# A change to a kernel

A Trainium2 kernel in Tile for eight cores. Each change is traced through the code before it is run; then its result is given, and at the end why.

## The inputs

From the reference program:

~~~python
kernel_name = 'mk_macaron_d1_jaxref_r8_3406a5'
~~~

The reference program's inputs, by name, type and shape, before any split over the cores:

~~~text
L0_attn_x: bfloat16 [4, 512, 128]
L0_attn_Wq: bfloat16 [128, 1024]
L0_attn_Wk: bfloat16 [128, 1024]
L0_attn_Wv: bfloat16 [128, 1024]
L0_attn_Wo: bfloat16 [1024, 128]
L0_ffn_router_w: bfloat16 [128, 8]
L0_ffn_w1: bfloat16 [8, 128, 128]
L0_ffn_w2: bfloat16 [8, 128, 128]
L0_ffn_shared_gate_up: bfloat16 [128, 256]
L0_ffn_shared_down: bfloat16 [128, 128]
L0_ffn_shared_gate_w: bfloat16 [128, 1]
~~~

## The kernel

This version passes the check below.

~~~python
from contextlib import contextmanager
import concourse.bass as bass
import concourse.tile as tile
from concourse import mybir
from concourse.masks import make_identity
F32 = mybir.dt.float32
BF = mybir.dt.bfloat16
H = mybir.dt.float16
ALU = mybir.AluOpType
ACT = mybir.ActivationFunctionType
AX = mybir.AxisListType
BIG = 1.0e30
ORDER = """
pA.6.@m pA.0.@ST eA.6.#0 pQ.0.@ST eA.0.#1 pQ.2.@o eQ.0.#0 pV.0.1.@m eQ.2.#1 pA.2.@ST eV.0.1.#0 S.0.1.@S S.1.0.@S eA.2.#0 pB.0.@ST red.0.1
pQ.4.@m eB.0.#0 pV.3.0.@o eQ.4.#0 pV.2.0.@ST red.1.0 S.0.2.@S eV.3.0.#0 S.0.0.@S red.0.2 eV.2.0.#0 pB.1.@o pA.4.@ST red.0.0 eB.1.#0 pB.4.@m
eA.4.#0 S.1.3.@S S.1.1.@S eB.4.#0 red.1.3 pV.0.0.@ST pV.2.1.@ST red.1.1 eV.0.0.#0 S.5.3.@S eV.2.1.#0 pB.2.@o red.5.3 S.0.3.@S eB.2.#0
qk.0.0.@ST red.0.3 S.1.2.@S pQ.6.@o red.1.2 pV.1.1.@m eQ.6.#0 S.2.1.@S mmax.0 mmax.1 S.3.2.@S eV.1.1.#0 maxes.0 red.2.1 gneg.0.#1 pV.1.0.@o
dd.0 pV.3.1.@m red.3.2 S.2.3.@S alpha.0 eV.1.0.#0 qk.0.1.@ST maxes.1 red.2.3 S.2.2.@S gneg.1.#1 eV.3.1.#0 dd.1 gtr.0.@o red.2.2 S.3.3.@S
gev.0.#0 alpha.1 gtr.1.@m red.3.3 S.2.0.@S gev.1.#0 bias.0.0 red.2.0 S.5.2.@S pexp.0.0 bias.0.1 red.5.2 S.3.0.@S pB.6.@o pexp.0.1 red.3.0
S.3.1.@S qk.1.1.@ST maxes.2 red.3.1 S.5.0.@S eB.6.#0 gneg.2.#1 qk.1.0.@ST dd.2 bias.1.1 red.5.0 S.4.0.@S pexp.1.1 bias.1.0 maxes.3 red.4.0
S.4.3.@S gneg.3.#1 dd.3 rsum.0.0.@o.h1 red.4.3 pexp.1.0 S.7.2.@S gtr.3.@m red.7.2 rsum.0.1 gtr.2.@ST S.5.1.@S gev.2.#0 lscan.0 qk.2.0.@ST
lnl.0 red.5.1 S.4.1.@S bias.2.0 qk.2.1.@ST esub.0.#0 red.4.1 pexp.2.0 S.4.2.@S bias.2.1 red.4.2 S.6.0.@S gev.3.#0 qk.3.0.@ST wscan.0
pexp.2.1 maxes.4 S.6.3.@S red.6.0 gneg.4.#1 bias.3.0 dd.4 gtr.4.@m red.6.3 wexp.0 rsum.2.0.@o.h2 alpha.2 rsum.2.1 pexp.3.0 wbc.0.#0 gev.4.#1
S.6.1.@S S.7.0.@S lscan.2 maxes.5 qk.4.0.@ST red.6.1 gneg.5.#1 alpha.4 bias.4.0 lnl.2 dd.5 wtr.0.@o red.7.0 pexp.4.0 esub.2.#1 gtr.5.@m
qk.4.1.@ST wmul.0.0.#1 bias.4.1 gev.5.#0 S.6.2.@S S.7.3.@S pexp.4.1 qk.3.1.@ST bias.3.1 red.6.2 rsum.1.0.@m.h0 rsum.1.1 pexp.3.1 wscan.2
qk.5.0.@ST red.7.3 S.7.1.@S bias.5.0 wexp.2 wmul.0.1.#1 lscan.1 alpha.3 red.7.1 rsum.3.0.@o.h2 lnl.1 wbc.2.#0 pexp.5.0 rsum.3.1
rsum.4.0.@ST.h0 maxes.6 esub.1.#1 maxes.7 rsum.4.1 lscan.3 gneg.6.#1 wtr.2.@m gneg.7.#0 wscan.1 dd.6 lscan.4 gtr.7.@o wexp.1 gtr.6.@ST
wmul.2.0.#0 lnl.3 qk.5.1.@ST wbc.1.#0 gev.6.#0 bias.5.1 alpha.6 gev.7.#1 lnl.4 qk.6.1.@ST wmul.2.1.#0 pexp.5.1 bias.6.1 wtr.1.@o esub.4.#0
esub.3.#0 wscan.4 pv.2.@m wscan.3 alpha.5 wmul.1.0.#0 wexp.4 wexp.3 pexp.6.1 wbc.4.#0 qk.7.0.@ST oev.2.#1 bias.7.0 wbc.3.#0 wmul.1.1.#0
wtr.4.@m pexp.7.0 dd.7 qk.6.0.@ST wmul.4.0.#1 bias.6.0 wtr.3.@o pexp.6.0 qk.7.1.@ST bias.7.1 wmul.4.1.#1 wmul.3.0.#0 alpha.7 rsum.5.0.@m.h1
pexp.7.1 rsum.5.1 rsum.6.0.@ST.h0 lscan.5 rsum.6.1 wmul.3.1.#0 rsum.7.0.@m.h1 lnl.5 rsum.7.1 esub.5.#0 lscan.6 pv.1.@ST wscan.5 lscan.7
lnl.6 wexp.5 lnl.7 esub.6.#0 pv.4.@m wbc.5.#1 esub.7.#1 wscan.6 wscan.7 wexp.6 wtr.5.@o oev.4.#1 oev.1.#0 wbc.6.#0 pv.3.@ST wexp.7
wmul.5.0.#1 wbc.7.#0 wtr.6.@m oev.3.#0 pv.0.@ST wmul.5.1.#1 wmul.6.0.#1 pv.5.@ST oev.0.#0 wtr.7.@o oev.5.#0 wo.0.0.@S wo.4.0 wo.0.1.@S
wmul.6.1.#1 wmul.7.0 wo.4.1 wo.5.1 wo.3.0 wo.2.1 wo.5.0 wo.1.0 wo.2.0 pv.6.@m wmul.7.1 pv7.0.@ST oev.6.#0 pv7.1.@ST oev7.0.#1 wo.6.0 wo.7.0
oev7.1.#0 wo.6.1 wo.3.1 wo.1.1 wo.7.1
"""
def input_shard_spec():
    return {"L0_attn_x": (("core_a", "core_b"), None, None)}
def kernel(tc, ins, outs):
    nc = tc.nc
    out = outs[0]
    x_d = ins["L0_attn_x"]
    with (
        tc.tile_pool(name="const", bufs=1) as cp,
        tc.tile_pool(name="work", bufs=2) as wp,
        tc.tile_pool(name="psum", bufs=1, space=bass.MemoryType.PSUM) as pp,
    ):
        pid = nc.partition_id()
        half = pid & 1
        partner = (pid & 6) + (1 - half)
        x_sb = cp.tile([128, 4, 128], BF, name="x_sb")
        nc.sync.dma_start(out=x_sb[:], in_=x_d[0].rearrange("(p t) d -> p t d", p=128))
        rw = cp.tile([128, 9], BF, name="rw")
        nc.scalar.dma_start(out=rw[:, 0:8], in_=ins["L0_ffn_router_w"][:, :])
        nc.scalar.dma_start(out=rw[:, 8:9], in_=ins["L0_ffn_shared_gate_w"][:, :])
        w1 = cp.tile([128, 8, 128], BF, name="w1")
        nc.sync.dma_start(out=w1[:], in_=ins["L0_ffn_w1"].rearrange("e d f -> d e f"))
        sgu = cp.tile([128, 256], BF, name="sgu")
        nc.sync.dma_start(out=sgu[:], in_=ins["L0_ffn_shared_gate_up"][:, :])
        w2 = cp.tile([128, 8, 128], BF, name="w2")
        nc.sync.dma_start(out=w2[:], in_=ins["L0_ffn_w2"].rearrange("e f d -> f e d"))
        sd = cp.tile([128, 128], BF, name="sd")
        nc.sync.dma_start(out=sd[:], in_=ins["L0_ffn_shared_down"][:, :])
        wq = cp.tile([128, 1024], BF, name="wq")
        nc.sync.dma_start(out=wq[:], in_=ins["L0_attn_Wq"][:, :])
        wk = cp.tile([128, 1024], BF, name="wk")
        nc.sync.dma_start(out=wk[:], in_=ins["L0_attn_Wk"][:, :])
        wv = cp.tile([128, 1024], BF, name="wv")
        nc.sync.dma_start(out=wv[:], in_=ins["L0_attn_Wv"][:, :])
        wo = cp.tile([128, 8, 128], BF, name="wo")
        nc.sync.dma_start(out=wo[:], in_=ins["L0_attn_Wo"].rearrange("(p r) n -> r p n", r=128))
        nc.scalar.preload_act_table_set("natural_log_exp_and_others")
        ident = cp.tile([128, 128], H, name="ident")
        make_identity(nc, ident[:])
        indP = cp.tile([128, 8, 16], H, name="indP")
        nc.gpsimd.memset(indP[:], 0.0)
        for r0 in (0, 64):
            nc.gpsimd.tensor_copy(indP[r0:r0 + 8], ident[r0:r0 + 8, r0:r0 + 8].unsqueeze(2).to_broadcast([8, 8, 16]))
        NG = 32
        rst = cp.tile([128, NG], F32, name="rst")
        nc.vector.memset(rst[:], 0.0)
        nc.vector.memset(rst[:].rearrange("p (a j) -> p a j", j=8)[:, :, 0:1], -BIG)
        gna = cp.tile([128, 8, 2, 2, 64], H, name="gna")
        nc.gpsimd.memset(gna[:].bitcast(F32), 0.0)
        dda = cp.tile([128, 8, 2, 4, 8], F32, name="dda")
        nc.gpsimd.memset(dda[:, :, 0], -BIG)
        nc.gpsimd.memset(dda[:, :, 1], 0.0)
        gns = [gna[:, k] for k in range(8)]
        dds = [dda[:, k] for k in range(8)]
        msk = cp.tile([128, NG], F32, name="msk")
        nc.gpsimd.memset(msk[:], 1.0)
        nc.gpsimd.memset(msk[:].rearrange("p (a j) -> p a j", j=8)[:, :, 7:8], 0.0)
        last = {}
        region = [0, False]
        placed = {}
        def after(a, b):
            if region[1] and placed.get(id(b)) == region[0]:
                return
            tc.add_manual_dep(a.ins, b.ins.name, mybir.DependencyInfo(mybir.DependencyClass.NoSync, mybir.DependencyReason.DATA), reason="order")
        def place(i):
            placed[id(i)] = region[0] if region[1] else -1
            return i
        @contextmanager
        def in_order():
            region[0] += 1
            with tc.manual_schedule():
                region[1] = True
                yield
                region[1] = False
        def load_set(name):
            i = place(nc.scalar.preload_act_table_set(name))
            if "act" in last:
                after(i, last["act"])
            last["set"] = i
        def act(*a, **k):
            i = place(nc.scalar.activation(*a, **k))
            if "set" in last:
                after(i, last["set"])
            last["act"] = i
            return i
        def layernorm(xin, nm, produce=None):
            st = [wp.tile([128, 6], F32, name=f"st_{nm}", bufs=6) for _ in range(2)]
            one = nm != "c"
            mvb, lvb, rsb = ([wp.tile([128, 2, n], F32, name=f"{v}_{nm}", bufs=6) for _ in range(2)] for v, n in (("mv", 2), ("lv", 1), ("rs", 1)))
            mv, lv, rs = ([v[0 if one else t][:, t] for t in range(2)] for v in (mvb, lvb, rsb))
            xn = [wp.tile([128, 128], H, name=f"xn_{nm}", bufs=6) for _ in range(2)]
            xc = [wp.tile([128, 128], F32, name=f"xc_{nm}", bufs=6) for _ in range(2)]
            if produce is not None:
                for t in range(2):
                    produce(t)
            for t in range(2):
                nc.vector.bn_stats(out=st[t][:], in_=xin[t])
                if not one:
                    nc.vector.bn_aggr(out=mv[t], in_=st[t][:])
                    act(lv[t], mv[t][:, 1:2], ACT.Ln, bias=eps[:, 0:1])
                    act(rs[t], lv[t], ACT.Exp, scale=-0.5)
            if one:
                for t in range(2):
                    nc.vector.bn_aggr(out=mv[t], in_=st[t][:])
                act(lvb[0][:], mvb[0][:, :, 1:2], ACT.Ln, bias=eps[:, 0:1])
                act(rsb[0][:], lvb[0][:], ACT.Exp, scale=-0.5)
            if nm != "b":
                load_set("silu_and_others")
            for t in range(2):
                nc.vector.tensor_scalar(out=xc[t][:], in0=xin[t], scalar1=mv[t][:, 0:1], scalar2=None, op0=ALU.subtract)
            for t in range(2):
                nc.vector.tensor_scalar(out=xn[t][:], in0=xc[t][:], scalar1=rs[t], scalar2=None, op0=ALU.mult)
            if nm == "c":
                for t in range(2):
                    nc.gpsimd.tensor_scalar(out=x2[:, t], in0=xc[t][:], scalar1=mv[t][:, 0:1], scalar2=None, op0=ALU.add)
            xnT = wp.tile([128, 256], H, name=f"xnT_{nm}")
            ps = [pp.tile([128, 128], H, name=f"tp_{nm}", tag=tag) for tag in "mo"]
            for t in range(2):
                tr = nc.tensor.transpose(ps[t][:], xn[t][:], ident[:])
            if nm == "a":
                warmers(1, 256, "S", tr)
            for t in range(2):
                nc.vector.tensor_copy(xnT[:, t * 128:(t + 1) * 128], ps[t][:])
            return xnT
        def ffn(xnT, xin, xout, nm):
            mm = nc.tensor.matmul
            lgp = pp.tile([128, 2, 9], F32, name=f"lg_{nm}", tag="m")
            for t in range(2):
                mm(lgp[:, t, :], lhsT=xnT[:, t * 128:(t + 1) * 128], rhs=rw[:], start=True, stop=True)
            hs = [pp.tile([128, 256], F32, name=f"hs_{nm}", tag="S", bufs=2) for _ in range(2)]
            for k in range(2):
                mm(hs[k][:], lhsT=sgu[:, k * 128:(k + 1) * 128], rhs=xnT[:], start=True, stop=True)
            hh = {0: pp.tile([128, 2, 256], F32, name=f"h0_{nm}", tag="o")[:]}
            hh[4] = pp.tile([128, 2, 256], F32, name=f"h4_{nm}", tag="ST", bufs=2)[:]
            h26 = pp.tile([128, 4, 256], F32, name=f"h2_{nm}", tag="ST", bufs=2)
            hh[2], hh[6] = h26[:, 0:2], h26[:, 2:4]
            def up(e):
                for k in range(2):
                    mm(hh[e][:, k, :], lhsT=w1[:, e + k, :], rhs=xnT[:], start=True, stop=True)
            for e in (0, 2, 6, 4):
                up(e)
            ss = {e: wp.tile([128, 2, 256], H, name=f"ss_{nm}{e}") for e in (0, 2, 4)}
            ss[6], ss[7] = (wp.tile([128, 1, 256], H, name=f"ss_{nm}{e}") for e in (6, 7))
            sg = wp.tile([128, 256], H, name=f"sg_{nm}")
            act(sg[:], hs[0][:], ACT.Silu)
            m8 = wp.tile([128, 2, 8], F32, name=f"m8_{nm}")
            for t in range(2):
                nc.vector.max(out=m8[:, t, :], in_=lgp[:, t, 0:8])
            ex = wp.tile([128, 2, 9], F32, name=f"ex_{nm}")
            nc.vector.tensor_copy(ex[:, :, 8:9], lgp[:, :, 8:9])
            nc.vector.tensor_tensor(out=ex[:, :, 0:8], in0=m8[:], in1=m8[:, :, 0:1].to_broadcast([128, 2, 8]), op=ALU.subtract)
            th = wp.tile([128, 2, 9], F32, name=f"th_{nm}")
            act(th[:], ex[:], ACT.Tanh, scale=0.5)
            tk = wp.tile([128, 2, 2, 8], F32, name=f"tk_{nm}")
            nc.vector.tensor_tensor(out=tk[:], in0=lgp[:, :, 0:8].unsqueeze(2).to_broadcast([128, 2, 2, 8]), in1=m8[:, :, 0:2].unsqueeze(3).to_broadcast([128, 2, 2, 8]), op=ALU.is_ge)
            sg2 = wp.tile([128, 2, 8], F32, name=f"sg2_{nm}")
            nc.vector.scalar_tensor_tensor(out=sg2[:], in0=tk[:, :, 0], scalar=-2.0, in1=tk[:, :, 1], op0=ALU.mult, op1=ALU.add)
            cw = [wp.tile([128, 8], H, name=f"cw_{nm}{t}") for t in range(2)]
            for t in range(2):
                nc.vector.scalar_tensor_tensor(out=cw[t][:], in0=sg2[:, t, :], scalar=th[:, t, 1:2], in1=tk[:, t, 1], op0=ALU.mult, op1=ALU.add)
            pl = nc.gpsimd
            dn = wp.tile([128, 2, 8], F32, name=f"dn_{nm}")
            pl.tensor_scalar(out=dn[:], in0=th[:, :, 0:8], scalar1=-1.0, scalar2=1.0, op0=ALU.mult, op1=ALU.add)
            up1 = wp.tile([128, 2, 8], F32, name=f"up1_{nm}")
            pl.tensor_scalar(out=up1[:], in0=th[:, :, 0:8], scalar1=2.0, scalar2=2.0, op0=ALU.mult, op1=ALU.add)
            rd = wp.tile([128, 2, 8], F32, name=f"rd_{nm}")
            act(ss[0][:], hh[0], ACT.Silu)
            act(ss[2][:], hh[2], ACT.Silu)
            act(ss[4][:], hh[4], ACT.Silu)
            for e in (6, 7):
                act(ss[e][:], hh[6][:, e - 6:e - 5], ACT.Silu)
            su = wp.tile([128, 1, 256], H, name=f"su_{nm}")
            hcs = {8: su}
            nc.vector.tensor_tensor(out=su[:, 0], in0=sg[:], in1=hs[1][:], op=ALU.mult)
            nc.vector.reciprocal(rd[:], dn[:])
            sw = wp.tile([128, 2, 1], F32, name=f"sw_{nm}")
            pl.tensor_scalar(out=sw[:], in0=th[:, :, 8:9], scalar1=0.25, scalar2=0.25, op0=ALU.mult, op1=ALU.add)
            pl.tensor_tensor(out=up1[:], in0=up1[:], in1=rd[:], op=ALU.mult)
            for w in (4, 2, 1):
                pl.tensor_tensor(out=up1[:, :, 0:w], in0=up1[:, :, 0:w], in1=up1[:, :, w:2 * w], op=ALU.add)
            den = wp.tile([128, 2, 1], F32, name=f"den_{nm}")
            pl.tensor_tensor(out=den[:], in0=up1[:, :, 0:1], in1=dn[:, :, 1:2], op=ALU.mult)
            def bcast(e, n, cb):
                for t in range(2):
                    for k in range(n):
                        nc.tensor.transpose(cb[:, k, t * 128:(t + 1) * 128], cw[t][:, e + k:e + k + 1].to_broadcast([128, 128]), ident[:])
            def weigh(e, n, cb):
                hcs[e] = wp.tile([128, n, 256], H, name=f"hc_{nm}{e}")
                nc.vector.tensor_tensor(out=hcs[e][:], in0=ss[e][:], in1=cb, op=ALU.mult)
            def down(e, n, acc):
                for k in range(n):
                    for t in range(2):
                        w = w2[:, e + k, :] if e < 8 else sd[:]
                        last["down"] = mm(acc[:, t, :], lhsT=hcs[e][:, k, t * 128:(t + 1) * 128], rhs=w, start=(e + k in (0, 8) and t == 0), stop=(e + k in (7, 8)), skip_group_check=True)
            def cbt(tag, bufs):
                return pp.tile([128, 2, 256], H, name=f"cb_{nm}", tag=tag, bufs=bufs)
            tmp = [wp.tile([128, 128], F32, name=f"tmp_{nm}{t}") for t in range(2)]
            cb0 = cbt("m", 1)
            bcast(0, 2, cb0)
            cb1 = cbt("S", 2)
            bcast(2, 2, cb1)
            weigh(0, 2, cb0[:])
            cb2 = cbt("S", 2)
            bcast(4, 2, cb2)
            weigh(2, 2, cb1[:])
            cb3 = cbt("o", 1)
            bcast(6, 2, cb3)
            ys = pp.tile([128, 2, 128], F32, name=f"ys_{nm}", tag="ST", bufs=2)
            for t in range(2):
                mm(ys[:, t], lhsT=su[:, 0, t * 128:(t + 1) * 128], rhs=sd[:], start=(t == 0), stop=(t == 1), skip_group_check=True)
            nc.scalar.activation(tmp[1][:], ys[:, 1], ACT.Copy, scale=sw[:, 1, :])
            if nm == "a":
                load_set("natural_log_exp_and_others")
            pl.tensor_tensor(out=tmp[1][:], in0=tmp[1][:], in1=xin[:, 1, :], op=ALU.add)
            y = pp.tile([128, 2, 128], F32, name=f"y_{nm}", tag="m")
            down(0, 2, y)
            weigh(4, 2, cb2[:])
            down(2, 2, y)
            weigh(6, 1, cb3[:, 0:1])
            weigh(7, 1, cb3[:, 1:2])
            down(4, 2, y)
            rec = wp.tile([128, 2], F32, name=f"rec_{nm}")
            nc.vector.reciprocal(rec[:], den[:, :, 0])
            down(6, 1, y)
            down(7, 1, y)
            nc.vector.scalar_tensor_tensor(out=tmp[0][:], in0=ys[:, 0], scalar=sw[:, 0, :], in1=xin[:, 0, :], op0=ALU.mult, op1=ALU.add)
            def finish(t):
                nc.vector.scalar_tensor_tensor(out=xout[:, t, :], in0=y[:, t, :], scalar=rec[:, t:t + 1], in1=tmp[t][:], op0=ALU.mult, op1=ALU.add)
            return finish
        eps = cp.tile([128, 1], F32, name="eps")
        nc.vector.memset(eps[:], 1e-5)
        idx = cp.tile([128, 4], H, name="idx")
        warm = cp.tile([128, 512], H, name="warm")
        nc.vector.memset(warm[:].bitcast(F32), 0.0)
        nc.vector.tensor_copy(idx[:, 0:1], warm[:, bass.ds(half, 1)])
        def warmers(n, w, tag, dep):
            for _ in range(n):
                wps = pp.tile([128, 512], F32, name="wps", tag=tag, bufs=2)
                w_i = nc.tensor.matmul(wps[:, 0:w], lhsT=warm[:, 0:128], rhs=warm[:, 0:w], start=True, stop=True)
                if dep is not None:
                    after(w_i, dep)
        wps = pp.tile([128, 512], F32, name="wps", tag="S", bufs=2)
        nc.tensor.matmul(wps[:, 0:256], lhsT=warm[:, 0:128], rhs=warm[:, bass.ds(half * 256, 256)], start=True, stop=True)
        warmers(4, 512, "S", None)
        warmers(1, 256, "S", None)
        xo = x_sb[:, bass.ds(half * 2, 2), :]
        xnT = layernorm([xo[:, t, :] for t in range(2)], "a")
        x1 = cp.tile([128, 2, 128], F32, name="x1")
        with in_order():
            finish1 = ffn(xnT, xo, x1, "a")
            warmers(12, 256, "S", None)
            x2T = layernorm([x1[:, t, :] for t in range(2)], "b", finish1)
        ind8 = cp.tile([128, 8], H, name="ind8")
        ind8f = cp.tile([128, 8], F32, name="ind8f")
        nc.vector.tensor_reduce(out=ind8f[:], in_=ident[:].rearrange("p (j i) -> p j i", i=16), axis=AX.X, op=ALU.add)
        nc.vector.tensor_copy(ind8[:], ind8f[:])
        x1p = cp.tile([128, 2, 2, 128], BF, name="x1p")
        nc.gpsimd.tensor_copy(x1p[:, 0], x1[:])
        nc.gpsimd.tensor_tensor(out=x1p[:, 1], in0=x1[:], in1=x1p[:, 0], op=ALU.subtract)
        xall = cp.tile([128, 8, 256], H, name="xall")
        with tc.collective(replica_groups=[list(range(8))], shared_outs=[xall[:]], sems=1) as cc:
            (recv,) = cc.sems
            inc = cc.remote_dma_broadcast_einops(xall[:], x2T[:], remote_sem=recv, repeat="R p f -> S p R f")
            cc.wait_inc(recv, inc, acquire=[xall[:]])
        QT = cp.tile([128, 8, 256], H, name="QT")
        KT = cp.tile([128, 8, 512], H, name="KT")
        V = cp.tile([128, 4, 16, 64], H, name="V")
        oT = cp.tile([128, 8, 256], H, name="oT")
        vec, sca, pool = nc.vector, nc.scalar, nc.gpsimd
        SPLIT = 2
        ts = {}
        BUFS = {"S": 2, "ST": 2, "m": 1, "o": 1}
        GROUP = {0: 1, 1: 1, 2: 2, 4: 2, 6: 2}
        def ptile(key, shape, dt, tag):
            if tag == "ST":
                big = pp.tile([128, 1024 if dt == F32 else 2048], dt, name="st", tag="ST", bufs=2)
                n = 1
                for d in shape[1:]:
                    n *= d
                t = big[:, 0:n]
                ts["big", key] = big
                if len(shape) == 3:
                    t = t.rearrange("p (a b) -> p a b", a=shape[1])
                elif len(shape) == 4:
                    t = t.rearrange("p (a b c) -> p a b c", a=shape[1], b=shape[2])
            else:
                t = pp.tile(shape, dt, name=f"ps_{tag}", tag=tag, bufs=BUFS[tag])[:]
            ts[key] = t
            return t
        def wtile(key, shape, dt, bufs=8):
            ts[key] = wp.tile(shape, dt, name=f"w_{key[0]}", bufs=bufs)
            return ts[key]
        def evac(out, in_, alt, scale=None):
            if alt:
                if scale is None:
                    vec.tensor_copy(out, in_)
                else:
                    vec.tensor_scalar(out=out, in0=in_, scalar1=scale, scalar2=None, op0=ALU.mult)
            elif scale is None:
                sca.copy(out, in_)
            else:
                sca.activation(out, in_, ACT.Copy, scale=scale)
        theirs = xall[:].rearrange("p r f -> p (r f)")
        def proj2(out, w, p, n, rhs):
            for i in range(n):
                nc.tensor.matmul(out[:, i, :], lhsT=w[:, (p + i) * 128:(p + i + 1) * 128], rhs=rhs, start=True, stop=True)
        def o_pA(p, _, tag, alt, heat):
            proj2(ptile(("A", p), [128, 2, 256], F32, tag), wk, p, 2, x2T[:])
        def o_eA(p, _, tag, alt, heat):
            evac(KT[:, p:p + 2, 0:256], ts["A", p], alt)
        def o_pB(p, _, tag, alt, heat):
            proj2(ptile(("B", p), [128, GROUP[p], 256], F32, tag), wk, p, GROUP[p], theirs[:, bass.ds(partner * 256, 256)])
        def o_eB(p, _, tag, alt, heat):
            evac(KT[:, p:p + GROUP[p], 256:512], ts["B", p], alt)
        def o_pQ(p, _, tag, alt, heat):
            proj2(ptile(("Q", p), [128, 2, 256], F32, tag), wq, p, 2, x2T[:])
        def o_eQ(p, _, tag, alt, heat):
            evac(QT[:, p:p + 2, :], ts["Q", p], alt, 0.125)
        def o_pV(kt, a, tag, alt, heat):
            v = ptile(("V", kt, a), [128, 512], F32, tag)
            lhsT = x2T[:, kt * 128:(kt + 1) * 128] if kt < 2 else theirs[:, bass.ds(partner * 256 + (kt - 2) * 128, 128)]
            nc.tensor.matmul(v, lhsT=lhsT, rhs=wv[:, a * 512:(a + 1) * 512], start=True, stop=True)
        def o_eV(kt, a, tag, alt, heat):
            evac(V[:, kt, 8 * a:8 * a + 8, :].rearrange("p h d -> p (h d)"), ts["V", kt, a], alt)
        def o_S(p, k, tag, alt, heat):
            qt, par = divmod(k, 2)
            rows = slice(par * 64, par * 64 + 64)
            s = ptile(("S", p, k), [128, 512], F32, tag)
            if p < SPLIT:
                for q in range(2):
                    nc.tensor.matmul(s[:, q * 256:(q + 1) * 256], lhsT=QT[rows, p, q * 128:(q + 1) * 128], rhs=KT[rows, p, qt * 256:(qt + 1) * 256], start=True, stop=True)
            else:
                nc.tensor.matmul(s, lhsT=QT[rows, p, qt * 128:(qt + 1) * 128], rhs=KT[rows, p, :], start=True, stop=True)
        def o_red(p, k, tag, alt, heat):
            for n in ("bm", "bo"):
                if (n, p) not in ts and (n == "bm" or p < SPLIT):
                    wtile((n, p), [128, 4, 8], F32)
            if p < SPLIT:
                o = ts["bm" if k < 2 else "bo", p][:].rearrange("p (q r) j -> p q r j", r=2)[:, :, k % 2, :]
                vec.tensor_reduce(out=o, in_=ts["S", p, k].rearrange("p (q t j i) -> p q j t i", q=2, j=8, i=16), axis=AX.XY, op=ALU.max)
            else:
                vec.tensor_reduce(out=ts["bm", p][:, k, :], in_=ts["S", p, k].rearrange("p (t j i) -> p j t i", j=8, i=16), axis=AX.XY, op=ALU.max)
        def o_mmax(p, _, tag, alt, heat):
            vec.tensor_tensor(out=ts["bm", p][:], in0=ts["bm", p][:], in1=ts["bo", p][:], op=ALU.max)
        def o_maxes(p, _, tag, alt, heat):
            m = wtile(("mx", p), [128, NG], F32)
            vec.tensor_tensor_scan(out=m[:], data0=rst[:], data1=ts["bm", p][:].rearrange("p a j -> p (a j)"), initial=-BIG, op0=ALU.add, op1=ALU.max)
        def gview(p):
            return gns[p].rearrange("p a b s -> p (a b) s")[:, :, 0:8], ts["mx", p][:].rearrange("p (a j) -> p a j", j=8)
        def o_gneg(p, _, tag, alt, heat):
            g, m3 = gview(p)
            (pool if alt else vec).tensor_scalar(out=g, in0=m3, scalar1=-1.0, scalar2=None, op0=ALU.mult)
        def o_dd(p, _, tag, alt, heat):
            g, m3 = gview(p)
            dd = dds[p]
            pool.tensor_tensor(out=dd[:, 0, :, 1:8], in0=g[:, :, 1:8], in1=g[:, :, 0:7], op=ALU.subtract)
            pool.tensor_tensor(out=dd[:, 1, :, 0:7], in0=m3[:, :, 0:7], in1=g[:, :, 1:8], op=ALU.add)
        def o_gtr(p, _, tag, alt, heat):
            gp = ptile(("gp", p), [128, 2, 128], H, tag)
            for qt in range(2):
                nc.tensor.transpose(gp[:, qt, :], gns[p][:, qt].rearrange("p b s -> p (b s)"), ident[:])
        def o_gev(p, _, tag, alt, heat):
            gT = wtile(("gT", p), [128, 256], H)
            evac(gT[:], ts["gp", p].rearrange("p a b -> p (a b)"), alt)
        def o_alpha(p, _, tag, alt, heat):
            al = wtile(("al", p), [128, NG], F32)
            act(al[:], dds[p][:, 0].rearrange("p a j -> p (a j)"), ACT.Exp)
        def o_qk(p, kk, tag, alt, heat):
            if ("PT", p) not in ts:
                wtile(("PT", p), [128, 2, 4, 256], H, bufs=8)
            st = ptile(("st", p, kk), [128, 2, 2, 256], F32, tag)
            for k1 in range(2):
                kt = 2 * kk + k1
                for par in range(2):
                    rows = slice(par * 64, par * 64 + 64)
                    nc.tensor.matmul(st[:, par, k1, :], lhsT=KT[rows, p, kt * 128:(kt + 1) * 128], rhs=QT[rows, p, :], start=(k1 == 0), stop=False, skip_group_check=True)
        def o_bias(p, kk, tag, alt, heat):
            for k1 in range(2):
                for par in range(2):
                    rows = slice(par * 64, par * 64 + 64)
                    nc.tensor.matmul(ts["st", p, kk][:, par, k1, :], lhsT=indP[rows].rearrange("p j i -> p (j i)"), rhs=ts["gT", p][rows, :], start=False, stop=True, skip_group_check=True)
        def o_pexp(p, kk, tag, alt, heat):
            act(ts["PT", p][:, :, 2 * kk:2 * kk + 2, :], ts["st", p, kk], ACT.Exp)
        def o_rsum(p, kk, tag, alt, heat):
            if kk == 0:
                ptile(("rp", p), [128, NG], F32, tag)
                if tag == "ST":
                    for _ in range(heat):
                        nc.tensor.matmul(ts["big", ("rp", p)][:, 512:1024], lhsT=warm[:, 0:128], rhs=warm[:], start=True, stop=True)
            for c in range(4):
                qt, par = divmod(c, 2)
                for kt in (2 * kk, 2 * kk + 1):
                    nc.tensor.matmul(ts["rp", p][:, c * 8:c * 8 + 8], lhsT=ts["PT", p][:, par, kt, qt * 128:(qt + 1) * 128], rhs=ind8[:], start=(kt == 0 and c == 0), stop=(kt == 3), skip_group_check=True)
        def o_lscan(p, _, tag, alt, heat):
            l = wtile(("l", p), [128, NG], F32)
            vec.tensor_tensor_scan(out=l[:], data0=ts["al", p][:], data1=ts["rp", p], initial=0.0, op0=ALU.mult, op1=ALU.add)
        def o_lnl(p, _, tag, alt, heat):
            ln = wtile(("ln", p), [128, NG], F32)
            act(ln[:], ts["l", p][:], ACT.Ln)
        def o_esub(p, _, tag, alt, heat):
            e = wtile(("e", p), [128, NG], F32)
            (pool if alt else vec).tensor_tensor(out=e[:], in0=dds[p][:, 1].rearrange("p a j -> p (a j)"), in1=ts["ln", p][:], op=ALU.subtract)
        def o_wscan(p, _, tag, alt, heat):
            lw = wtile(("lw", p), [128, NG], F32)
            vec.tensor_tensor_scan(out=lw[:, ::-1], data0=msk[:, ::-1], data1=ts["e", p][:, ::-1], initial=0.0, op0=ALU.mult, op1=ALU.add)
        def o_wexp(p, _, tag, alt, heat):
            w = wtile(("w", p), [128, NG], H)
            act(w[:], ts["lw", p][:], ACT.Exp)
        def o_wbc(p, _, tag, alt, heat):
            w16 = wtile(("w16", p), [128, 4, 128], H)
            (vec if alt else pool).tensor_copy(w16[:].rearrange("p a (j i) -> p (a j) i", i=16), ts["w", p][:].unsqueeze(2).to_broadcast([128, NG, 16]))
        def o_wtr(p, _, tag, alt, heat):
            W = ptile(("W", p), [128, 2, 256], H, tag)
            for c in range(4):
                qt, par = divmod(c, 2)
                nc.tensor.transpose(W[:, par, qt * 128:(qt + 1) * 128], ts["w16", p][:, c, :], ident[:])
        def o_wcp(p, _, tag, alt, heat):
            w = wtile(("Ws", p), [128, 2, 256], H)
            sca.copy(w[:].rearrange("p a b -> p (a b)"), ts["W", p].rearrange("p a b -> p (a b)"))
        def o_wmul(p, i, tag, alt, heat):
            PT, W = ts["PT", p], ts["W", p]
            if ("Ws", p) in ts:
                par, kk = divmod(i, 2)
                v = PT[:, par, 2 * kk:2 * kk + 2]
                pool.tensor_tensor(out=v, in0=v, in1=ts["Ws", p][:, par, :].unsqueeze(1).to_broadcast([128, 2, 256]), op=ALU.mult)
            elif alt:
                if i == 0:
                    vec.tensor_tensor(out=PT[:], in0=PT[:], in1=W.unsqueeze(2).to_broadcast([128, 2, 4, 256]), op=ALU.mult)
            elif p < 7:
                vec.tensor_tensor(out=PT[:, i], in0=PT[:, i], in1=W[:, i, :].unsqueeze(1).to_broadcast([128, 4, 256]), op=ALU.mult)
            else:
                q = slice(i * 128, i * 128 + 128)
                vec.tensor_tensor(out=PT[:, :, :, q], in0=PT[:, :, :, q], in1=W[:, :, q].unsqueeze(2).to_broadcast([128, 2, 4, 128]), op=ALU.mult)
        def pv_mm(o, p, q):
            for kt in range(4):
                for par in range(2):
                    nc.tensor.matmul(o[par * 64:par * 64 + 64, :], lhsT=V[:, kt, 2 * p + par, :], rhs=ts["PT", p][:, par, kt, q], start=(kt == 0), stop=(kt == 3))
        def o_pv(p, _, tag, alt, heat):
            pv_mm(ptile(("op", p), [128, 256], F32, tag), p, slice(0, 256))
        def o_oev(p, _, tag, alt, heat):
            evac(oT[:, p, :], ts["op", p], alt)
        def o_pv7(q, _, tag, alt, heat):
            pv_mm(ptile(("op7", q), [128, 128], F32, tag), 7, slice(q * 128, q * 128 + 128))
        def o_oev7(q, _, tag, alt, heat):
            evac(oT[:, 7, q * 128:(q + 1) * 128], ts["op7", q], alt)
        def o_wo(p, qt, tag, alt, heat):
            first = ("ap", qt) not in ts
            if first:
                ptile(("ap", qt), [128, 128], F32, tag or "S")
                ts["wo", qt] = 0
                for k in range(2):
                    nc.tensor.matmul(ts["ap", qt], lhsT=ident[:], rhs=x1p[:, k, qt, :], start=(k == 0), stop=False, skip_group_check=True)
            ts["wo", qt] += 1
            last["wo"] = nc.tensor.matmul(ts["ap", qt], lhsT=oT[:, p, qt * 128:(qt + 1) * 128], rhs=wo[:, p, :], start=False, stop=(ts["wo", qt] == 8), skip_group_check=True)
        table = {k[2:]: f for k, f in list(locals().items()) if k.startswith("o_")}
        order = in_order()
        order.__enter__()
        for word in ORDER.split():
            f = word.split(".")
            ids = [int(v) for v in f[1:] if v.isdigit()] + [0]
            opt = {v[0]: v[1:] for v in f[1:] if not v.isdigit()}
            table[f[0]](ids[0], ids[1], opt.get("@"), int(opt.get("#", 0)), int(opt.get("h", 0)))
        order.__exit__(None, None, None)
        x2 = cp.tile([128, 2, 128], F32, name="x2")
        with in_order():
            warmers(9, 256, "ST", None)
            x3T = layernorm([ts["ap", t] for t in range(2)], "c")
        mine = cp.tile([128, 2, 128], BF, name="mine")
        with in_order():
            finish3 = ffn(x3T, x2[:], mine, "c")
            for t in range(2):
                finish3(t)
        every = cp.tile([128, 8, 256], BF, name="every")
        flat = mine[:].rearrange("p t d -> p (t d)")
        full = out.rearrange("b (p h t) d -> p b h (t d)", p=128, h=2)
        with tc.collective(replica_groups=[list(range(8))], shared_outs=[every[:]], sems=4) as cc:
            parts = [slice(32 * k, 32 * k + 32) for k in range(4)]
            incs = [cc.remote_dma_broadcast_einops(every[q], flat[q], remote_sem=sem, repeat="R p f -> S p R f") for q, sem in zip(parts, cc.sems)]
            for q, sem, inc in zip(parts, cc.sems, incs):
                cc.wait_inc(sem, inc, acquire=[every[q]])
        for q, eng in zip(parts, (nc.sync, nc.scalar) * 2):
            eng.dma_start(out=full[q], in_=every[q].rearrange("p (b h) f -> p b h f", h=2))
~~~

## The check

Each version is built for the chip and then run in the instruction-level simulator with its race detector on. The run must end, and the outputs must be finite and agree with the reference within bounds. A version can fail by a data race, a semaphore race, a deadlock, NaN or inf, wrong values, a read of memory that it has not written, or a refusal by the build. The simulator fills memory that was never written with NaN and refuses most reads of bytes that still belong to an earlier tile. Tile gives a tile its slot at its first write; tiles of one tag take their slots in the order in which the code first writes them, while other ready work may be reordered; a deadlock over slots is found when the kernel is built.

## Change 1, to the kernel above

~~~diff
--- before.py
+++ after.py
@@ -153,41 +153,42 @@
             for t in range(2):
                 tr = nc.tensor.transpose(ps[t][:], xn[t][:], ident[:])
             if nm == "a":
-                warmers(1, 256, "S", tr)
+                warmers(1, 256, "S", None)
             for t in range(2):
                 nc.vector.tensor_copy(xnT[:, t * 128:(t + 1) * 128], ps[t][:])
             return xnT
         def ffn(xnT, xin, xout, nm):
             mm = nc.tensor.matmul
-            lgp = pp.tile([128, 2, 9], F32, name=f"lg_{nm}", tag="m")
-            for t in range(2):
-                mm(lgp[:, t, :], lhsT=xnT[:, t * 128:(t + 1) * 128], rhs=rw[:], start=True, stop=True)
+            lgp = [pp.tile([128, 9], F32, name=f"lg_{nm}", tag=tag, bufs=bufs) for tag, bufs in (("m", 1), ("ST", 2))]
+            for t in range(2):
+                mm(lgp[t][:], lhsT=xnT[:, t * 128:(t + 1) * 128], rhs=rw[:], start=True, stop=True)
             hs = [pp.tile([128, 256], F32, name=f"hs_{nm}", tag="S", bufs=2) for _ in range(2)]
             for k in range(2):
                 mm(hs[k][:], lhsT=sgu[:, k * 128:(k + 1) * 128], rhs=xnT[:], start=True, stop=True)
             hh = {0: pp.tile([128, 2, 256], F32, name=f"h0_{nm}", tag="o")[:]}
-            hh[4] = pp.tile([128, 2, 256], F32, name=f"h4_{nm}", tag="ST", bufs=2)[:]
-            h26 = pp.tile([128, 4, 256], F32, name=f"h2_{nm}", tag="ST", bufs=2)
-            hh[2], hh[6] = h26[:, 0:2], h26[:, 2:4]
+            h24 = pp.tile([128, 4, 256], F32, name=f"h2_{nm}", tag="ST", bufs=2)
+            hh[2], hh[4] = h24[:, 0:2], h24[:, 2:4]
+            hh[6] = pp.tile([128, 2, 256], F32, name=f"h6_{nm}", tag="ST", bufs=2)[:]
             def up(e):
                 for k in range(2):
                     mm(hh[e][:, k, :], lhsT=w1[:, e + k, :], rhs=xnT[:], start=True, stop=True)
-            for e in (0, 2, 6, 4):
+            for e in (0, 2, 4, 6):
                 up(e)
             ss = {e: wp.tile([128, 2, 256], H, name=f"ss_{nm}{e}") for e in (0, 2, 4)}
             ss[6], ss[7] = (wp.tile([128, 1, 256], H, name=f"ss_{nm}{e}") for e in (6, 7))
             sg = wp.tile([128, 256], H, name=f"sg_{nm}")
             act(sg[:], hs[0][:], ACT.Silu)
             m8 = wp.tile([128, 2, 8], F32, name=f"m8_{nm}")
-            for t in range(2):
-                nc.vector.max(out=m8[:, t, :], in_=lgp[:, t, 0:8])
             ex = wp.tile([128, 2, 9], F32, name=f"ex_{nm}")
-            nc.vector.tensor_copy(ex[:, :, 8:9], lgp[:, :, 8:9])
+            for t in range(2):
+                nc.vector.max(out=m8[:, t, :], in_=lgp[t][:, 0:8])
+                nc.vector.tensor_copy(ex[:, t, 8:9], lgp[t][:, 8:9])
             nc.vector.tensor_tensor(out=ex[:, :, 0:8], in0=m8[:], in1=m8[:, :, 0:1].to_broadcast([128, 2, 8]), op=ALU.subtract)
             th = wp.tile([128, 2, 9], F32, name=f"th_{nm}")
             act(th[:], ex[:], ACT.Tanh, scale=0.5)
             tk = wp.tile([128, 2, 2, 8], F32, name=f"tk_{nm}")
-            nc.vector.tensor_tensor(out=tk[:], in0=lgp[:, :, 0:8].unsqueeze(2).to_broadcast([128, 2, 2, 8]), in1=m8[:, :, 0:2].unsqueeze(3).to_broadcast([128, 2, 2, 8]), op=ALU.is_ge)
+            for t in range(2):
+                nc.vector.tensor_tensor(out=tk[:, t], in0=lgp[t][:, 0:8].unsqueeze(1).to_broadcast([128, 2, 8]), in1=m8[:, t, 0:2].unsqueeze(2).to_broadcast([128, 2, 8]), op=ALU.is_ge)
             sg2 = wp.tile([128, 2, 8], F32, name=f"sg2_{nm}")
             nc.vector.scalar_tensor_tensor(out=sg2[:], in0=tk[:, :, 0], scalar=-2.0, in1=tk[:, :, 1], op0=ALU.mult, op1=ALU.add)
             cw = [wp.tile([128, 8], H, name=f"cw_{nm}{t}") for t in range(2)]
@@ -207,14 +208,8 @@
             su = wp.tile([128, 1, 256], H, name=f"su_{nm}")
             hcs = {8: su}
             nc.vector.tensor_tensor(out=su[:, 0], in0=sg[:], in1=hs[1][:], op=ALU.mult)
-            nc.vector.reciprocal(rd[:], dn[:])
             sw = wp.tile([128, 2, 1], F32, name=f"sw_{nm}")
             pl.tensor_scalar(out=sw[:], in0=th[:, :, 8:9], scalar1=0.25, scalar2=0.25, op0=ALU.mult, op1=ALU.add)
-            pl.tensor_tensor(out=up1[:], in0=up1[:], in1=rd[:], op=ALU.mult)
-            for w in (4, 2, 1):
-                pl.tensor_tensor(out=up1[:, :, 0:w], in0=up1[:, :, 0:w], in1=up1[:, :, w:2 * w], op=ALU.add)
-            den = wp.tile([128, 2, 1], F32, name=f"den_{nm}")
-            pl.tensor_tensor(out=den[:], in0=up1[:, :, 0:1], in1=dn[:, :, 1:2], op=ALU.mult)
             def bcast(e, n, cb):
                 for t in range(2):
                     for k in range(n):
@@ -222,11 +217,10 @@
             def weigh(e, n, cb):
                 hcs[e] = wp.tile([128, n, 256], H, name=f"hc_{nm}{e}")
                 nc.vector.tensor_tensor(out=hcs[e][:], in0=ss[e][:], in1=cb, op=ALU.mult)
-            def down(e, n, acc):
-                for k in range(n):
-                    for t in range(2):
-                        w = w2[:, e + k, :] if e < 8 else sd[:]
-                        last["down"] = mm(acc[:, t, :], lhsT=hcs[e][:, k, t * 128:(t + 1) * 128], rhs=w, start=(e + k in (0, 8) and t == 0), stop=(e + k in (7, 8)), skip_group_check=True)
+            def down(e, n):
+                for t in range(2):
+                    for k in range(e, e + n):
+                        last["down"] = mm(y[t][:], lhsT=hcs[e][:, k - e, t * 128:(t + 1) * 128], rhs=w2[:, k, :], start=(k == 0), stop=(k == 7))
             def cbt(tag, bufs):
                 return pp.tile([128, 2, 256], H, name=f"cb_{nm}", tag=tag, bufs=bufs)
             tmp = [wp.tile([128, 128], F32, name=f"tmp_{nm}{t}") for t in range(2)]
@@ -235,6 +229,12 @@
             cb1 = cbt("S", 2)
             bcast(2, 2, cb1)
             weigh(0, 2, cb0[:])
+            nc.vector.reciprocal(rd[:], dn[:])
+            pl.tensor_tensor(out=up1[:], in0=up1[:], in1=rd[:], op=ALU.mult)
+            for w in (4, 2, 1):
+                pl.tensor_tensor(out=up1[:, :, 0:w], in0=up1[:, :, 0:w], in1=up1[:, :, w:2 * w], op=ALU.add)
+            den = wp.tile([128, 2, 1], F32, name=f"den_{nm}")
+            pl.tensor_tensor(out=den[:], in0=up1[:, :, 0:1], in1=dn[:, :, 1:2], op=ALU.mult)
             cb2 = cbt("S", 2)
             bcast(4, 2, cb2)
             weigh(2, 2, cb1[:])
@@ -247,20 +247,20 @@
             if nm == "a":
                 load_set("natural_log_exp_and_others")
             pl.tensor_tensor(out=tmp[1][:], in0=tmp[1][:], in1=xin[:, 1, :], op=ALU.add)
-            y = pp.tile([128, 2, 128], F32, name=f"y_{nm}", tag="m")
-            down(0, 2, y)
+            y = [pp.tile([128, 128], F32, name=f"y_{nm}", tag=tag, bufs=bufs) for tag, bufs in (("m", 1), ("S", 2))]
+            down(0, 2)
             weigh(4, 2, cb2[:])
-            down(2, 2, y)
+            down(2, 2)
             weigh(6, 1, cb3[:, 0:1])
             weigh(7, 1, cb3[:, 1:2])
-            down(4, 2, y)
+            down(4, 2)
+            down(6, 1)
+            down(7, 1)
+            nc.vector.scalar_tensor_tensor(out=tmp[0][:], in0=ys[:, 0], scalar=sw[:, 0, :], in1=xin[:, 0, :], op0=ALU.mult, op1=ALU.add)
             rec = wp.tile([128, 2], F32, name=f"rec_{nm}")
             nc.vector.reciprocal(rec[:], den[:, :, 0])
-            down(6, 1, y)
-            down(7, 1, y)
-            nc.vector.scalar_tensor_tensor(out=tmp[0][:], in0=ys[:, 0], scalar=sw[:, 0, :], in1=xin[:, 0, :], op0=ALU.mult, op1=ALU.add)
             def finish(t):
-                nc.vector.scalar_tensor_tensor(out=xout[:, t, :], in0=y[:, t, :], scalar=rec[:, t:t + 1], in1=tmp[t][:], op0=ALU.mult, op1=ALU.add)
+                nc.vector.scalar_tensor_tensor(out=xout[:, t, :], in0=y[t][:], scalar=rec[:, t:t + 1], in1=tmp[t][:], op0=ALU.mult, op1=ALU.add)
             return finish
         eps = cp.tile([128, 1], F32, name="eps")
         nc.vector.memset(eps[:], 1e-5)
@@ -279,9 +279,9 @@
         warmers(4, 512, "S", None)
         warmers(1, 256, "S", None)
         xo = x_sb[:, bass.ds(half * 2, 2), :]
-        xnT = layernorm([xo[:, t, :] for t in range(2)], "a")
         x1 = cp.tile([128, 2, 128], F32, name="x1")
         with in_order():
+            xnT = layernorm([xo[:, t, :] for t in range(2)], "a")
             finish1 = ffn(xnT, xo, x1, "a")
             warmers(12, 256, "S", None)
             x2T = layernorm([x1[:, t, :] for t in range(2)], "b", finish1)
~~~

### Trace

1. Hunks in order.
   - (a) The warmer inside `layernorm` "a" drops its dependency on `tr`.
   - (b) `lgp` becomes two `[128, 9]` PSUM tiles, tags m and ST.
   - (c) `h24` (ST) holds experts 2-5 and `hh[6]` gets its own ST tile; the order of `up` is 0, 2, 4, 6.
   - (d) max, copy and is_ge run per `t`.
   - (e) `reciprocal(rd)` and the `up1`/`den` chain move after `weigh(0, ...)`.
   - (f) `down` loses `acc`, loops `t` outside `k`, and writes `y[t]`.
   - (g) `y` becomes two tiles, tags m and S; `rec` moves after `tmp[0]`.
   - (h) `finish` reads `y[t][:]`.
   - (i) `layernorm` "a" moves inside the first `in_order()`.

2. PSUM space. Tags m and o take 1 bank each. S takes 2 slots of 1 bank. ST takes 2 slots of 4 KiB, which is 4 banks. The total is 8. The new tiles are 36 bytes (`lgp`), 512 bytes (`y[t]`), 4 KiB (`h24`, the same as `h26` was) and 2 KiB (`h6`). No tag grows, so the sum stays 8 banks.

3. Hunk (a) with (i). The warmer's matmul writes a fresh S tile and reads only `warm`, which was memset earlier. Nothing reads the result. The dropped dependency concerned order only, and the warmer follows the transposes in the code of a region that keeps engine order. No data edge is lost.

4. Tag m in the first region: `ps[0]`, `lgp[0]`, `cb0`, `y[0]`, `ps[0]` of "b".
   - `lgp[0]` needs `tensor_copy(xnT[:, 0:128], ps[0])`, which its own lhsT needs as well.
   - `cb0` needs the reads of `lgp[0]`: max, copy and is_ge at t=0. All are written before `bcast(0, 2, cb0)`.
   - `y[0]` needs `weigh(0, 2, cb0[:])`, earlier in code.
   - The next `ps[0]` needs `finish(0)`, called by `produce` before it.
   - Tag o: `ps[1]`, `hh[0]`, `cb3`, `ps[1]`. Each previous reader is written first.

5. Tag ST: `lgp[1]`, `h24`, `h6`, `ys`. Two slots go to `lgp[1]` and `h24`. The first write of `h6`, in `up(6)`, needs a slot back. `h24` is read by ACT later, and `lgp[1]` is read by max, copy and `tk[:, 1]`, all written in the code after `up(6)`. Can this be a slot deadlock?
   - The PE queue before `up(6)` holds the transposes, the warmer, both `lgp` matmuls, both `hs` matmuls, and `up` 0, 2 and 4. None needs `up(6)`.
   - The vector queue up to the release holds the two `xnT` copies, max t0, copy t0, max t1, copy t1, the `ex` subtract, tk t0 and tk t1. These need `lgp` and `m8` only. None needs `th`, ACT, or any PE work after `lgp[1]`.
   - So with order kept per engine, VectorE frees the slot while PE stands at `up(6)`, and there is no cycle. It would be one only if the region fixed a single order across all engines. The printed code does not show the inside of `manual_schedule`. The stated rule orders first writes within a tag and lets other ready work proceed, so the readers may run. The suspicion stays as residual risk.

6. `ys` after that: a slot comes from `h24` after `ss[2]` and `ss[4]`, or from `h6` after `ss[6]` and `ss[7]`. All four ACT reads are written before `ys`, and they need only `up`. This closes.

7. Tag S: wps, `hs[0]`, `hs[1]`, `cb1`, `cb2`, `y[1]`, then 12 warmers.
   - `cb1` takes the slot of `hs[0]` after `sg`; `cb2` takes that of `hs[1]` after `su`.
   - `y[1]` takes the slot of `cb1` after `weigh(2, 2, cb1[:])`, written before `down(0, 2)`.
   - The warmers run while `y[1]` is live until `finish(1)`. The first takes the slot of `cb2`, free after `weigh(4)`. Later ones can reuse that slot from the free pool, since each is released by its own matmul.
   - Even if one needed the slot of `y[1]`, `finish(1)` needs only the downs, `rec` and `tmp[1]`, none of them behind a warmer.

8. Accumulation. `down(0, 2)` runs t=0: k=0 with start, k=1; then t=1: k=0 with start, k=1. `down(4, 2)` runs k=4 and 5 for each t. `down(7, 1)` runs k=7 with index `k - e` = 0 and stop. The Trainium skill's PSUM page says a first matmul clears the bits of its whole 2 KiB bank on the quadrants it writes. Formerly both halves shared one bank, hence `start` only at t=0. Now `y[0]` and `y[1]` lie in different tags and so different banks, and a start for each is right. Dropping `skip_group_check` leaves one open group per bank.

9. Late binding: `down` reads `y` from the enclosing scope, and `y = [...]` is assigned before the first call. The `sd` case of the old `down` (e = 8) was never called, because `ys` uses `sd` directly.

10. Expert mapping. `up(2)` writes `h24[:, 0:2]`, exactly 2 KiB, the first bank. `up(4)` writes `h24[:, 2:4]`, the second. `ss[4]` reads `hh[4]`; `ss[6]` and `ss[7]` read `hh[6][:, 0:1]` and `[:, 1:2]`. Each expert's index in `w1[:, e + k, :]` is unchanged.

11. Router shapes. `tk[:, t]` is [128, 2, 8]. in0 is `lgp[t][:, 0:8]` broadcast over the middle; in1 is `m8[:, t, 0:2]` broadcast over the last. Index 0 compares with the top value and index 1 with the second, as `sg2` expects. One input is in PSUM and one in SBUF, within the limit of one PSUM tensor input that the Trainium skill's PSUM page gives. `ex[:, t, 8:9]` for both t plus the subtract fill all 18 columns before `th` reads them.

12. Moved chain. `rd` reads `dn` and is written before the `up1` product. `den` is written before `reciprocal(rec, den)`, and `rec` before `finish`. Pool order is `dn`, `up1`, `sw`, product, three folds, `den`, then the `tmp[1]` add. The vector `rec` waits on `den`, which waits on vector `rd`, earlier. No cycle; all operands of Pool are SBUF tiles.

13. Hunk (i). `eps` and `ident` are made before. The Ln and Exp run before `load_set("silu_and_others")`, and `after` skips edges only where both calls were placed in the same region, whose engine order is kept. The first table preload stands earlier in the code, outside the region as before. The Tanh and Silu of `ffn` follow the load in code. VectorE already read `xo` at a register offset inside the region, in `tmp[0]`. The order ACT Ln, Exp, set, then `sg`, `th` needs no later vector work.

14. Weighing. Values, banks and operands close. The riskiest new access is the first write of `h6` into the slot of `lgp[1]`. It is closed by the vector `tk[:, t]` line at t=1, which depends on nothing behind `up(6)`. What remains is a slot deadlock at build if the manual region orders all engines as one list. The forecast is a pass, with D as the alternative.

Verdict before the run: it passes the check (chance of passing: 70 in 100).

### Result

The version passed the check.

## Why change 1 passed

A near version read memory that it had not written, or went out of bounds:

~~~text
concourse.bass_interp.WorkerFailure: Worker process crashed during simulation: 1 (exit code 1), 2 (exit code 1), 3 (exit code 1), 4 (exit code 1), 5 (exit code 1), 6 (exit code 1), 7 (exit code 1), 8 (exit code 1)
Worker 1 raised RuntimeError: Attempt to read data for sbuf tensor rd_a_253 (id: 51) accessed memory that's uninitialized
(The other workers' errors are in this exception's `raised`, and on stderr.)
~~~

From that version to this one:

~~~diff
--- before.py
+++ after.py
@@ -211,17 +211,4 @@
             sw = wp.tile([128, 2, 1], F32, name=f"sw_{nm}")
             pl.tensor_scalar(out=sw[:], in0=th[:, :, 8:9], scalar1=0.25, scalar2=0.25, op0=ALU.mult, op1=ALU.add)
-            act(ss[4][:], hh[4], ACT.Silu)
-            for e in (6, 7):
-                act(ss[e][:], hh[6][:, e - 6:e - 5], ACT.Silu)
-            su = wp.tile([128, 1, 256], H, name=f"su_{nm}")
-            hcs = {8: su}
-            nc.vector.tensor_tensor(out=su[:, 0], in0=sg[:], in1=hs[1][:], op=ALU.mult)
-            sw = wp.tile([128, 2, 1], F32, name=f"sw_{nm}")
-            pl.tensor_scalar(out=sw[:], in0=th[:, :, 8:9], scalar1=0.25, scalar2=0.25, op0=ALU.mult, op1=ALU.add)
-            pl.tensor_tensor(out=up1[:], in0=up1[:], in1=rd[:], op=ALU.mult)
-            for w in (4, 2, 1):
-                pl.tensor_tensor(out=up1[:, :, 0:w], in0=up1[:, :, 0:w], in1=up1[:, :, w:2 * w], op=ALU.add)
-            den = wp.tile([128, 2, 1], F32, name=f"den_{nm}")
-            pl.tensor_tensor(out=den[:], in0=up1[:, :, 0:1], in1=dn[:, :, 1:2], op=ALU.mult)
             def bcast(e, n, cb):
                 for t in range(2):
@@ -244,4 +231,9 @@
             weigh(0, 2, cb0[:])
             nc.vector.reciprocal(rd[:], dn[:])
+            pl.tensor_tensor(out=up1[:], in0=up1[:], in1=rd[:], op=ALU.mult)
+            for w in (4, 2, 1):
+                pl.tensor_tensor(out=up1[:, :, 0:w], in0=up1[:, :, 0:w], in1=up1[:, :, w:2 * w], op=ALU.add)
+            den = wp.tile([128, 2, 1], F32, name=f"den_{nm}")
+            pl.tensor_tensor(out=den[:], in0=up1[:, :, 0:1], in1=dn[:, :, 1:2], op=ALU.mult)
             cb2 = cbt("S", 2)
             bcast(4, 2, cb2)
~~~

The break could most easily have come where `nc.vector.reciprocal(rd[:], dn[:])` moved below `weigh(0, 2, cb0[:])`. The Pool product `pl.tensor_tensor(out=up1[:], in0=up1[:], in1=rd[:], op=ALU.mult)` is the reader of `rd`. Tile derives a read-after-write wait from the order in which the code writes the accesses, so the reciprocal must stand above the product. Here it stands on the line directly above, with the folds and `den` following, and `reciprocal(rec[:], den[:, :, 0])` later still.

The near version moved the reciprocal but left the product, the folds and `den` above `bcast`. There the product is the only printed reader of `rd` and comes before its only writer, so it had nothing to wait for. The message names the buffer, `rd_a_253`, as uninitialized. The two hunks delete the early chain and put it back after the reciprocal. The first hunk also deletes a repeated copy of the `ss[4]`, `ss[6]`, `ss[7]`, `su` and `sw` lines, none of which touches `rd`.

The other risk is the ST tag. `hh[6]` needs a slot back from `lgp[1]` or `h24` while TensorE stands at `up(6)`. The VectorE reads of `lgp[1]` end with `tk[:, t]` at t=1 and depend on nothing behind `up(6)`, so the slot returns. Separate `y[0]` and `y[1]` banks make a start for each sound, by the PSUM page's zero-region rule.

On a chip. No chip run of this version is shown, and a pass in the simulator leaves that open.

The trace in hindsight. Step 12 decided it: `rd` "is written before the `up1` product".

Step 5 is false in "These need `lgp` and `m8` only": its list includes the two `xnT` copies, which read `ps[t]`. The list also leaves out the layernorm's `bn_stats`, `bn_aggr`, subtract and multiply, which hunk (i) brought into the region. That multiply reads `rs`, which ScalarE's Exp writes, so "None needs `th`, ACT" does not hold for the whole queue; the Exp stands before `up(6)` in the code and needs nothing behind it, so the slot still returns.

Step 6 is false in "they need only `up`": in the ordered region those ACT reads also stand behind `sg` and `th`, and `th` needs VectorE's `ex`. The slot is still freed.

Steps 5 and 14 left open how `manual_schedule` orders engines, which is not printed; the pass settles that no slot deadlock arises at build.

To carry over. When a change moves the write of a small intermediate such as `rd` later in the code, check that every reader, on other engines too, moved below it, since in straight code Tile does not make a read wait for a write that follows it.
